# A change to a kernel

A Trainium2 kernel in Tile. Each change is traced through the code before it is run; then its result is given, and at the end why.

## The inputs

The reference program's inputs, by name, type and shape:

~~~text
x: float32 [4, 512, 512]
ctx_1024: float32 [4, 512, 256]
mask_BxS2_bf1: bool [4, 512]
L0_attn_Wq_w: float32 [512, 512]
L0_attn_Wq_b: float32 [512]
L0_attn_Wk_w: float32 [32, 512]
L0_attn_Wk_b: float32 [32]
L0_attn_Wv_w: float32 [32, 512]
L0_attn_Wv_b: float32 [32]
L0_xattn_Wq: float32 [128, 256]
L0_xattn_bq: float32 [128]
L0_xattn_Wk: float32 [128, 256]
L0_xattn_bk: float32 [128]
L0_ffn_gate_up_packed: int32 [2816, 64]
L0_ffn_gate_up_scales: float16 [4, 2816]
L0_ffn_down_packed: int32 [512, 176]
L0_ffn_down_scales: float16 [11, 512]
L1_attn_Wqkv_w: float32 [1536, 512]
L1_attn_Wqkv_b: float32 [1536]
L1_attn_out_w: float32 [512, 512]
L1_attn_out_b: float32 [512]
L1_xattn_Wq: float32 [512, 2048]
L1_xattn_Wk: float32 [256, 1024]
L1_xattn_Wv: float32 [256, 1024]
L1_xattn_Wo: float32 [2048, 512]
L1_ffn_Wr: float32 [32, 512]
L1_ffn_U: float32 [32, 512, 16]
L1_ffn_V: float32 [32, 16, 512]
L1_ffn_attr: float32 [32, 32]
L1_ffn_Wa: float32 [1, 32]
~~~

## The kernel

This version passes the check below. Parts that the changes do not touch are left out, as marked.

~~~python
import heapq
import math
from contextlib import ExitStack, nullcontext
import concourse.bass as bass
import concourse.tile as tile
from concourse import mybir
from concourse.masks import make_identity
from concourse._compat import with_exitstack
F32 = mybir.dt.float32
F32R = mybir.dt.float32r
F16 = mybir.dt.float16
BF16 = mybir.dt.bfloat16
U16 = mybir.dt.uint16
# ... lines 14 to 17 left out
AX = mybir.AxisListType
P = 128
NB = 4
S = 512
D = 512
QT = S // P
KC = D // P
NH = 16
HD = 32
HG = P // HD
CD = 256
CC = CD // P
FI = 1408
NI = FI // P
XH = 128
NS = 32
R = 16
LN_EPS = 1e-5
RMS_EPS = 1e-6
BIG = 1e30
# ... lines 38 to 44 stand in the diff
ADD0, ADD1 = 1, 0
BANKS = {"mm": 5, "sc": 2, "acc": 1}
Y = "acc", "mm", "mm", "mm"
TAGS = {"pj": "mm", "st": "mm"}
LN0, LN1 = 1.5, 1.5
SUMS = 6.5
# ... lines 51 to 62 stand in the diff
        self.tile, self.ops = tile, ops
    def _op(name):
        return lambda self, *a, **k: View(self.tile, self.ops + ((name, a, k),))
    __getitem__, rearrange, bitcast = _op("__getitem__"), _op("rearrange"), _op("bitcast")
    unsqueeze, to_broadcast = _op("unsqueeze"), _op("to_broadcast")
    def real(self):
        got = self.tile.real()
        for name, a, k in self.ops:
            got = getattr(got, name)(*a, **k)
        return got
    def dtype(self):
        got = self.tile.dtype
        for name, a, _ in self.ops:
            got = a[0] if name == "bitcast" else got
        return got
    def box(self):
        got = [(0, n) for n in self.tile.shape]
        for name, a, _ in self.ops:
            if name == "bitcast":
                continue
            if name == "__getitem__":
                for d, i in enumerate(a[0] if isinstance(a[0], tuple) else a):
                    if isinstance(i, slice):
                        lo, hi, _ = i.indices(self.tile.shape[d])
                    else:
                        lo, hi = i, i + 1
                    got[d] = lo, hi
            break
        return tuple(got)
class Tile_:
    def __init__(self, shape, dtype, make, key, cap):
        self.shape, self.dtype, self.make, self.key, self.cap = shape, dtype, make, key, cap
        self.got, self.seen, self.slot = None, [], None
    def real(self):
        if self.got is None:
            self.got = self.make(self.slot)
        return self.got
class Pool_:
    def __init__(self, pool, bufs, n):
        self.pool, self.bufs, self.n = pool, bufs, n
    def tile(self, shape, dtype, **k):
        tag = k.get("tag") or k["name"]
        def make(slot):
            where = {} if slot is None else {"tag": f"{tag}.{slot}", "bufs": 1}
            return self.pool.tile(list(shape), dtype, name=k["name"], **where)
        return View(Tile_(shape, dtype, make, (self.n, tag), k.get("bufs", self.bufs)))
class Task:
    def __init__(self, n, engine):
        self.n, self.engine, self.calls, self.preds, self.tiles = n, engine, [], set(), set()
        self.time = self.delay = 0.0
class Recorder:
    def __init__(self):
        self.tasks = []
        for e in ("tensor", "vector", "scalar", "gpsimd", "sync"):
            setattr(self, e, RecordedEngine(self, e))
    def add(self, engine, name, a, k):
        outs = [v for v in (a[0], k.get("accum_out")) if isinstance(v, View)]
        if name == "tensor_tensor_reduce":
# ... lines 121 to 129 stand in the diff
            self.tasks.append(t)
        t.calls.append((name, a, k))
        t.time, t.delay = cost(engine, name, outs, ins, k, len(t.calls))
        for views, w in ((ins, False), (outs, True)):
            for v in views:
                t.tiles.add(v.tile)
                box, keep = v.box(), []
                for b, u, uw in v.tile.seen:
                    meet = all(p < r and q < s for (p, s), (q, r) in zip(b, box))
                    if meet and (w or uw) and u is not t:
                        t.preds.add(u)
                    inside = all(q <= p and s <= r for (p, s), (q, r) in zip(b, box))
                    if not (w and inside):
                        keep.append((b, u, uw))
                keep.append((box, t, w))
                v.tile.seen = keep
class RecordedEngine:
    def __init__(self, rec, engine):
        self.rec, self.engine = rec, engine
    def __getattr__(self, name):
        return lambda *a, **k: self.rec.add(self.engine, name, a, k)
def width(v):
    n = 1
    for lo, hi in v.box()[1:]:
        n *= hi - lo
    return n
def cost(engine, name, outs, ins, k, nth):
    n = width((outs or ins)[0])
    narrow = any(v.dtype() in (U8, U16, F16, BF16) for v in (outs or ins)[:1])
    if engine == "sync" or name == "dma_start":
        lo, hi = (outs or ins)[0].box()[0]
        return 0.65, n * (hi - lo) * (2 if narrow else 4) / 360e3
    if engine == "tensor":
        f = ins[-1].dtype() == F32
# ... lines 164 to 174 stand in the diff
            return 0.04 + n * 0.00083, 0
        return 0.95 if n < 64 else 0.17 + n * 0.00206, 0
    if engine == "scalar":
        accum = k.get("accum_out") is not None
        return 0.05 + n * 0.00083 + 0.093 * max(extra, accum) + 0.135 * accum, 0
    if name == "reciprocal":
# ... lines 181 to 185 left out
    sb = all(v.tile.key[0] != "ps" for v in ins)
# ... lines 187 to 198 left out
def arrange(tasks):
    for t in tasks:
        t.left, t.next, t.start = len(t.preds), [], None
    for t in tasks:
        for p in t.preds:
            p.next.append(t)
    tags = {}
    for t in tasks:
        for tile in sorted(t.tiles, key=id):
            if tile.cap and not hasattr(tile, "users"):
                tile.users, tile.end = 0, 0.0
                tag = tags.setdefault(
                    tile.key, {"n": 0, "lo": 0, "got": set(), "free": [(0.0, i) for i in range(tile.cap)], "wait": []}
                )
                tile.at, tile.tag, tile.live = tag["n"], tag, False
# ... lines 214 to 220 left out
    events, due = [], set()
    def wake(t, e):
        ev = max(t, free[e]), e
        if ev not in due:
            due.add(ev)
            heapq.heappush(events, ev)
    def arm(t):
        est = 0.0
        for p in t.preds:
            est = max(est, p.end + LATENCY[p.engine].get(t.engine, 0.0))
        heapq.heappush(future[t.engine], (est, t.n, t))
        wake(est, t.engine)
    def room(t, now):
        for tile in t.tiles:
            if tile.cap and not tile.live:
                tag = tile.tag
                n = tile.at - tag["lo"] - sum(1 for g in tag["got"] if g < tile.at)
                if len(tag["free"]) <= n:
                    tag["wait"].append(t.engine)
                    return None
                at = sorted(tag["free"])[n if STRICT else 0][0]
# ... lines 242 to 245 left out
    def take(t, now):
# ... lines 247 to 251 left out
                tag["got"].add(tile.at)
# ... lines 253 to 261 left out
        if t.engine == "sync":
            dma["free"] = max(dma["free"], t.end + 0.65) + t.delay
            t.end = dma["free"] + 0.9
            dma["ends"].append(t.end)
            if len(dma["ends"]) >= 8:
                free["sync"] = max(free["sync"], dma["ends"][-8])
        for tile in t.tiles:
            if tile.cap:
                tile.users -= 1
                tile.end = max(tile.end, t.end)
                if not tile.users:
                    heapq.heappush(tile.tag["free"], (tile.end + SLOT, tile.slot))
                    for e in tile.tag["wait"]:
                        wake(tile.end + SLOT, e)
# ... lines 276 to 278 left out
            if not u.left:
                arm(u)
        wake(free[t.engine], t.engine)
# ... lines 282 to 288 stand in the diff
        if now < free[e]:
            continue
        while future[e] and future[e][0][0] <= now:
# ... lines 292 to 299 stand in the diff
            back.append((n, t))
        for b in back:
            heapq.heappush(ready[e], b)
        if got:
            take(got, now)
            done.append(got)
        elif future[e]:
            wake(future[e][0][0], e)
    assert len(done) == len(tasks), (len(done), len(tasks))
    return done
@with_exitstack
def decoder_kernel(ctx: ExitStack, tc: tile.TileContext, a: dict, out: bass.AP):
# ... lines 312 to 314 left out
    def pool(name, bufs, n=None, **k):
        return Pool_(ctx.enter_context(tc.tile_pool(name=name, bufs=bufs or 1, **k)), bufs, n or name)
    base = pool("base", None)
    small = pool("small", 4)
    wp = pool("weights", WBUFS)
    tp_ = pool("tiles", TBUFS)
# ... lines 321 to 329 stand in the diff
    nc.scalar.dma_start(mask8, a["mask_col"])
    scales16 = base.tile([P, 2 * NI * KC], F16, name="scales16")
    nc.scalar.dma_start(scales16, a["gu_cols"])
    scales = base.tile([P, 2 * NI * KC], F32, name="scales")
    ident = base.tile([P, P], F32, name="ident")
    make_identity(real, ident.real())
    identr = base.tile([P, P], F32R, name="identr")
    nc.vector.tensor_copy(identr, ident)
    ones = base.tile([P, HD], F32, name="ones")
# ... lines 339 to 346 left out
    nc.gpsimd.iota(desc_i, pattern=[[-1, NS]], base=NS, channel_multiplier=0)
    desc = base.tile([P, NS], F32, name="desc")
    nc.vector.tensor_copy(desc, desc_i)
# ... lines 350 to 355 stand in the diff
        for j, fn in enumerate(fns):
            clock["n"] += 1
            heapq.heappush(plan, (t0 + (t1 - t0) * (j + 0.5) / len(fns), clock["n"], fn))
    def after(dt, fn):
        put(clock["now"] + dt, clock["now"] + dt, [fn])
    def urgent(n):
        return tc.high_priority(n) if n else nullcontext()
    def f32(t):
        return t.bitcast(F32)
    def T(dt=F32, shape=(P, S), name="t"):
        return tp_.tile(list(shape), dt, tag="t", name=name)
    def pair(shape=(P, S), name="p"):
        return T(F32R, shape, name + "h"), T(F32R, shape, name + "l")
    def psum(tag):
        tag = TAGS.get(tag, tag)
        return ps.tile([P, S], F32, tag=tag, name=tag, bufs=BANKS[tag])
    def mm(dst, pairs, start=True, stop=True):
        for i, (l, r) in enumerate(pairs):
            nc.tensor.matmul(
                dst, lhsT=l, rhs=r, start=start and i == 0, stop=stop and i == len(pairs) - 1
            )
    def three(dst, pairs, start=True, stop=True):
        got = []
        for (lh, ll), (rh, rl) in pairs:
            got += [(lh, rh), (lh, rl), (ll, rh)]
        mm(dst, got, start, stop)
    def at(pr, *ix):
        return pr[0][ix], pr[1][ix]
    def split(pr, src, bias=None, dt=0.3):
        hi, lo = pr
        def high():
          with urgent(UH):
            if bias is None:
                nc.scalar.copy(hi, src)
            else:
                nc.scalar.activation(hi, src, AF.Identity, bias=bias)
        def low():
          with urgent(UL):
            if bias is None:
                nc.vector.tensor_tensor(lo, src, f32(hi), ALU.subtract)
            else:
                nc.vector.scalar_tensor_tensor(lo, src, bias, f32(hi), ALU.add, ALU.subtract)
        after(dt, high)
        after(dt + 0.7, low)
    def split_sbuf(pr, src, dt, act=False):
        hi, lo = pr
        after(dt, lambda: nc.scalar.copy(hi, src) if act else nc.vector.tensor_copy(hi, src))
        after(dt + 0.8, lambda: nc.gpsimd.tensor_tensor(lo, src, f32(hi), ALU.subtract))
    def inv_sqrt(dst, src):
        nc.gpsimd.tensor_tensor(dst, src, mhalf, ALU.pow)
    def add_to_x(t, src):
        nc.vector.tensor_tensor(x[:, t, :], x[:, t, :], src, ALU.add)
    tok = lambda t: slice(t * P, (t + 1) * P)
    ALL = slice(None)
    stored, early = {}, []
    def split_weight(key, src, cols, keep=True, act=False):
        w = wp.tile([P, 2, S], F32R, tag="w", name="w")
        st = T(name="ws")
        nc.sync.dma_start(st if cols is None else st.rearrange("p (c o) -> p c o", c=cols), src)
        split_sbuf((w[:, 0, :], w[:, 1, :]), st, 3.5, act)
        if keep:
            stored[key] = dram.tile([P, 2, S], F32R, name=f"scr_{len(stored)}")
            after(8, lambda: nc.sync.dma_start(f32(stored[key]), f32(w)))
        return w
    def weight(t, key, src, cols=None, keep=False):
        got = {}
        def load():
# ... lines 423 to 435 stand in the diff
        return parts
    def chunks(w):
        return w.rearrange("(c p) o -> p c o", p=P)
    def layernorm_T(t0, t1, b, before=None):
        st = {"hT": [None] * KC, "h": [None] * QT}
        def stats(t):
            if t == 0:
                st["mv"] = small.tile([P, QT, 2], F32, name="mv")
            s6 = small.tile([P, 6], F32, name="s6")
            nc.vector.bn_stats(s6, x[:, b * QT + t, :])
            nc.vector.bn_aggr(st["mv"][:, t, :], s6)
        def rstd():
            var = small.tile([P, QT], F32, name="var")
            nc.vector.tensor_scalar(var, st["mv"][:, :, 1], LN_EPS, None, ALU.add)
            st["rstd"] = small.tile([P, QT], F32, name="rstd")
# ... lines 451 to 461 left out
        def turn(c):
            tp = psum("pj")
            for t in range(QT):
                nc.tensor.transpose(tp[:, tok(t)], st["h"][t][:, c * P : (c + 1) * P], ident)
            st["hT"][c] = pair(name="hT")
            split(st["hT"][c], tp)
        m, n = t0 + (t1 - t0) * 0.45, t0 + (t1 - t0) * 0.7
        put(t0, m, [lambda t=t: stats(t) for t in range(QT)])
        put(m, m, [rstd])
        put(m + 0.1, n, [lambda t=t: norm(t) for t in range(QT)])
        put(n, t1, [lambda c=c: turn(c) for c in range(KC)])
        return st["hT"]
    def context(t, b):
        cT = []
        def load(c):
            st = T(name="cst")
            nc.sync.dma_start(st, a["ctxT"][c * P : (c + 1) * P, b * S : (b + 1) * S])
            pr = pair(name="cT")
            split_sbuf(pr, st, 3.5)
            cT.append(pr)
        put(t, t + 1, [lambda c=c: load(c) for c in range(CC)])
        return cT
    def project(t0, t1, w, hT, n, done, tag="pj"):
        pieces(t0, t1, n, lambda k: (w(k), at(hT[k])), done, tag)
    def pieces(t0, t1, n, operands, done, tag="pj", wide=False):
        got = {}
# ... lines 488 to 498 left out
        got = [T(F32R, name="stack") for _ in range(HG)]
# ... lines 500 to 504 left out
        for part in range(2):
# ... lines 506 to 511 left out
    def group(t0, per, u, keys, values, done, on_dve, lead):
        def score(h, t):
            if h == 0 and t == 0:
                u["nm"] = small.tile([P, QT, HG], F32, name="nm")
            sc = psum("sc")
            nc.tensor.matmul(
                sc, lhsT=u["qs"][h][0:M0, tok(t)], rhs=keys(h)[0:M0, :], start=True, stop=True
# ... lines 519 to 521 left out
                    nc.vector.tensor_reduce(u["nm"][:, t, h : h + 1], sc, AX.X, ALU.max, negate=True)
            after(0.3, most)
        def maxima():
            nm = u["nm"]
# ... lines 526 to 528 left out
            def turn():
                tag = TAGS.get("pj", "pj")
                tp = ps.tile([P, S], F32R, tag=tag, name="pjm", bufs=BANKS[tag])
                for t in range(QT):
                    nc.tensor.transpose(
                        tp[0 : 2 * HG, tok(t)],
                        nms[:, t, :, :].rearrange("p h j -> p (h j)"),
                        identr,
                    )
                mT = T(F32R, name="mT")
                after(0.3, lambda: nc.scalar.copy(mT[0 : 2 * HG, :], f32(tp)[0 : 2 * HG, :]))
                for h in range(HG):
                    after(
                        0.9,
                        lambda h=h: nc.sync.dma_start(
                            f32(u["qs"][h])[M0 : M0 + 2, :], f32(mT)[2 * h : 2 * h + 2, :]
                        ),
                    )
            after(1.2, turn)
        u["pT"], u["acc"] = {}, [None] * HG
        def exps(k, h):
# ... lines 550 to 562 left out
            def add():
                if k == 1:
                    u["acc"][h] = T(name="acc")
                first = u["pT"][0, h] if k == 1 else u["acc"][h]
                eng = nc.vector if k == QT - 1 and h < on_dve else nc.gpsimd
                eng.tensor_tensor(u["acc"][h], first, pT, ALU.add)
# ... lines 569 to 584 left out
        def sums():
            pd = psum("pj")
            rows = [u["acc"]] + [[u["pT"][QT - 1, h] for h in range(HG)]] * (on_dve < 0)
            for n, row in enumerate(rows):
                for h in range(HG):
                    nc.tensor.matmul(
                        pd[h * HD : (h + 1) * HD, :],
# ... lines 592 to 596 left out
            done(u["oT"], pd)
        put(
            t0 - lead[0] * per,
            t0 - lead[1] * per,
            [lambda h=h, t=t: score(h, t) for h in range(HG) for t in range(QT)],
        )
        put(t0 - lead[1] * per + 1, t0 - lead[1] * per + 1, [maxima])
        put(t0, t0 + per, [lambda k=k, h=h: exps(k, h) for k in range(QT) for h in range(HG)])
        for k in range(QT):
            e = t0 + per * (4 * k + 5.5) / 16
# ... lines 607 to 612 stand in the diff
    wkv = weight(-25, "kv0", chunks(a["wkv0"]), KC)
    for b in range(NB):
        tb = now + 4 * b * per - (A0 + 0.25) * per
        hT = layernorm_T(tb - (0.25 + LN0) * per, tb - 0.25 * per, b)
        kv = {}
        def turn_values(kv=kv):
            pv = psum("pj")[:, 0 : QT * HD].rearrange("p (k e) -> p k e", k=QT)
            for k in range(QT):
                nc.tensor.transpose(pv[:, k, :], kv["vT"][M0:P, tok(k)], ident[M0:P, M0:P])
            kv["v"] = small.tile([P, QT, HD], F32, name="v", bufs=2)
            nc.vector.tensor_copy(kv["v"], pv)
        def keys_values(pk, kv=kv, turn_values=turn_values):
            ks = kv["ks"] = T(F32R, name="ks")
            nc.gpsimd.memset(f32(ks)[M0:P, :], 1.0)
            nc.scalar.activation(ks[0:M0, :], pk[0:M0, :], AF.Identity, bias=cols[0:M0, 4:5])
            r = slice(HD, 2 * HD)
            after(
                0.8,
                lambda: nc.vector.scalar_tensor_tensor(
                    ks[r, :], pk[r, :], cols[r, 4:5], f32(ks)[r, :], ALU.add, ALU.subtract
# ... lines 633 to 635 left out
            nc.scalar.activation(
                kv["vT"][M0:P, :], pk[M0:P, :], AF.Identity, bias=cols[M0:P, 4:5]
            )
            after(2.5, turn_values)
        project(tb - 0.25 * per, tb, lambda k: wkv(slice(k * P, (k + 1) * P)), hT, KC, keys_values)
        for c in range(KC):
            t0 = now + (4 * b + c) * per
            u = {}
            def queries(pq, u=u, c=c):
                q = pair(name="q")
                split(q, pq, cols[:, c : c + 1], 2.5)
                u["qs"] = stacks(q, (0, 0, 1), 3.6)
            project(
                t0 - A0 * per - W0,
                t0 - A0 * per + W0,
                lambda k, c=c: wq0[k](slice(c * P, (c + 1) * P)),
                hT,
                KC,
                queries,
# ... lines 655 to 668 stand in the diff
                        nc.tensor.transpose(pon[:, tok(t)], oT[:, tok(t)], ident)
                    on = T(name="on")
                    def over():
                        nc.vector.tensor_tensor(
                            on.rearrange("p (g e) -> p g e", e=HD),
                            pon.rearrange("p (g e) -> p g e", e=HD),
                            rd.rearrange("p t h -> p (t h)")
                            .unsqueeze(2)
                            .to_broadcast([P, QT * HG, HD]),
                            ALU.mult,
                        )
                    def add():
                        xc = x[:, b * QT : (b + 1) * QT, c * P : (c + 1) * P]
                        nc.gpsimd.tensor_tensor(
                            xc, xc, on.rearrange("p (t e) -> p t e", t=QT), ALU.add
# ... lines 684 to 718 stand in the diff
            lambda: dve.tensor_scalar(
                w, w, shift, 0xF000, ALU.logical_shift_left, ALU.bitwise_and
            ),
            lambda: dve.tensor_scalar(f, w, 6, 0x3E00, ALU.logical_shift_right, ALU.bitwise_or),
            lambda: dve.tensor_scalar(g, fb, 0.25, -0.25, ALU.min, ALU.add),
# ... lines 724 to 790 stand in the diff
            if t % 2:
                nc.vector.tensor_copy(ys[t], y[t])
            else:
                nc.scalar.copy(ys[t], y[t])
        ss = small.tile([P, QT], F32, name="ss")
        rr = small.tile([P, QT], F32, name="rr")
        def square(t):
            sq = T(name="sq")
            nc.scalar.activation(sq, ys[t], AF.Square, accum_out=ss[:, t : t + 1])
        def root():
            ms = small.tile([P, QT], F32, name="ms")
            nc.vector.tensor_scalar(ms, ss, 1.0 / D, RMS_EPS / 256, ALU.mult, ALU.add)
            inv_sqrt(rr, ms)
        def add(t):
            xt = x[:, b * QT + t, :]
            nc.vector.scalar_tensor_tensor(xt, ys[t], rr[:, t : t + 1], xt, ALU.mult, ALU.add)
        for t in range(QT):
            after(1 + t, lambda t=t: square(t))
            after(8 + t, lambda t=t: add(t))
# ... lines 810 to 816 stand in the diff
        y = {}
        for i in range(NI):
            t0 = tb + i * per
            st = {}
            def silu(pg, st=st):
                st["g"] = T(name="sg")
                nc.scalar.activation(st["g"], pg, AF.Silu, scale=4.0)
            def times(pu, st=st):
                hm = T(name="hm")
                nc.vector.tensor_tensor(hm, st["g"], pu, ALU.mult)
# ... lines 827 to 883 stand in the diff
    def load_bias():
        bias_row["t"] = T(name="outb")
        nc.sync.dma_start(bias_row["t"], a["outb"].to_broadcast([P, D]))
    put(now - 3.2 * per, now - 3.2 * per, [load_bias])
    for b in range(NB):
        tb = now + 4 * b * per - (A1 + 0.2) * per
        hT = layernorm_T(tb - LN1 * per, tb, b)
        def add_bias(t, b=b):
            xt = x[:, b * QT + t, :]
            nc.gpsimd.tensor_tensor(xt, xt, bias_row["t"], ALU.add)
        put(tb + 0.1 * per, tb + 2 * per, [lambda t=t, f=add_bias: f(t) for t in range(QT)])
        wv = [
            weight(
                tb + (0.9 + 0.1 * c) * per,
                ("v1", c),
                a["wqkv1"][c * P : (c + 1) * P, 2 * D : 3 * D],
                keep=True,
            )
            for c in range(KC)
# ... lines 903 to 917 left out
        for c in range(KC):
            t0 = now + (4 * b + c) * per
            u = {}
            for j in range(2):
                n0 = j * D + c * P
                w = weight(
# ... lines 924 to 927 left out
                    keep=True,
# ... lines 929 to 947 left out
            def normalise(w, pd, c=c, oT=oT):
                rd = T(name="rdT")
# ... lines 950 to 974 left out
        for t in range(QT):
            to = te + 0.7 * per * (t + 0.5) / QT
            pieces(
# ... lines 978 to 981 left out
                lambda po, t=t, b=b: add_to_x(b * QT + t, po),
            )
    now += 16 * per
    per = PER_X1
    now += GAP_X1
    for b in range(NB):
        tb = now + NH * b * per
        cT = context(tb - 3.2 * per, b)
        hT = layernorm_T(tb - 1.9 * per, tb - 1.1 * per, b)
# ... lines 991 to 997 left out
        for g in range(4):
            tg = tb + 4 * g * per
            kv = {"k": [None] * 2, "v": [None] * 2}
            wk = weight(
# ... lines 1002 to 1005 left out
                keep=True,
            )
            wv = weight(
# ... lines 1009 to 1012 left out
                keep=True,
# ... lines 1014 to 1043 left out
            for i in range(4):
                h = 4 * g + i
                t0 = tg + i * per
                wq = weight(
# ... lines 1048 to 1051 left out
                    keep=True,
# ... lines 1053 to 1065 left out
                def score(t, u=u, kv=kv, i=i, mk=mk):
                    sc = psum("sc")
                    three(sc, [(at(u["q"], ALL, tok(t)), at(kv["k"][i // 2]))])
                    pe = u["pe"][t] = T(name="pe")
                    nm = small.tile([P, 1], F32, name="nmc", bufs=6)
# ... lines 1071 to 1075 left out
                    den = small.tile([P, 1], F32, name="denc", bufs=6)
# ... lines 1077 to 1080 left out
                def scale(t, u=u):
                    rec = small.tile([P, 1], F32, name="recc", bufs=6)
# ... lines 1083 to 1085 left out
                def turn(k, u=u):
                    tp = psum("st")
                    for t in range(QT):
                        nc.tensor.transpose(
                            tp[:, tok(t)], u["pe"][t][:, k * P : (k + 1) * P], ident
                        )
                    u["pT"][k] = pair(name="pT")
                    split(u["pT"][k], tp)
# ... lines 1094 to 1114 left out
            wo = [
                weight(
# ... lines 1117 to 1119 left out
                    keep=True,
# ... lines 1121 to 1123 left out
            def project_out(t, b=b, oT=oT, wo=wo):
                po = psum("pj")
# ... lines 1126 to 1129 left out
    per = PER_R1
    now += GAP_R1
    r1 = {}
    def prepare():
# ... lines 1134 to 1145 left out
        wr = r1["wr"] = tuple(
            small.tile([P, KC, NS], F32R, name=f"wr{j}", bufs=1) for j in range(2)
# ... lines 1148 to 1160 left out
    def slots(name):
        return small.tile([P, QT, NS], F32, name=name, bufs=2)
# ... lines 1163 to 1173 left out
    for b in range(NB):
        t0 = now + b * per
        hT = layernorm_T(t0 - 2.1 * per, t0 - 1.5 * per, b)
# ... lines 1177 to 1187 left out
        def gates(u=u):
# ... lines 1189 to 1191 left out
            sc = slots("scn")
# ... lines 1193 to 1195 left out
            o1 = first_max(sc, m1, "o1")
# ... lines 1197 to 1215 left out
        def inner(t, u=u, hT=hT):
            pu = psum(("acc", "st")[t % 2])
            three(pu, [(at(hT[c], ALL, tok(t)), wu[c]()) for c in range(KC)])
            gu = u["gu"][t] = T(name="gu")
# ... lines 1220 to 1225 left out
        def turn(c, u=u):
            tp = psum("st")
            for t in range(QT):
                nc.tensor.transpose(tp[:, tok(t)], u["gu"][t][:, c * P : (c + 1) * P], ident)
            u["gT"][c] = pair(name="gT")
            split(u["gT"][c], tp)
        def outer(t, u=u, b=b):
            po = psum("pj")
# ... lines 1234 to 1243 left out
    for key, src, c in early:
# ... lines 1245 to 1255 left out
    done = arrange(nc.tasks)
# ... lines 1257 to 1266 left out
def _layout(i):
# ... lines 1268 to 1276 left out
    got = {
        "x": i["x"],
        "ctxT": i["ctx_1024"].reshape(NB * S, CD).T,
        "mask_row": mask,
        "mask_col": mask.reshape(NB * QT, P).T,
        "cols": np.concatenate(
# ... lines 1283 to 1290 left out
        ),
        "outb": i["L1_attn_out_b"][None],
        "wq0": i["L0_attn_Wq_w"].T,
# ... lines 1294 to 1300 stand in the diff
        "wqkv1": i["L1_attn_Wqkv_w"].T,
        "wout1": i["L1_attn_out_w"].T,
        "xwq1": i["L1_xattn_Wq"],
# ... lines 1304 to 1307 left out
        "wu1": i["L1_ffn_U"].transpose(1, 0, 2).reshape(D, NS * R),
        "wrv1": i["L1_ffn_V"].reshape(NS * R, D),
# ... lines 1310 to 1326 left out
~~~

## The check

Each version is built for the chip and then run in the instruction-level simulator with its race detector on. The run must end, and the outputs must be finite and agree with the reference within bounds. A version can fail by a data race, a semaphore race, a deadlock, NaN or inf, wrong values, a read of memory that it has not written, or a refusal by the build. The simulator fills memory that was never written with NaN and refuses most reads of bytes that still belong to an earlier tile. Tile gives a tile its slot at its first write; tiles of one tag take their slots in the order in which the code first writes them, while other ready work may be reordered; a deadlock over slots is found when the kernel is built.

## Change 1, to the kernel above

~~~diff
--- before.py
+++ after.py
@@ -38,7 +38,8 @@
 TBUFS = 57
 WBUFS = 11
 START = 45.0
-PER_L0, PER_X0, PER_FF, PER_F1, PER_L1, PER_X1, PER_R1 = 16.5, 19.5, 7.8, 6.1, 22.5, 13.5, 25.0
+DQ = 100.0
+PER_L0, PER_X0, PER_F1, PER_L1, PER_X1, PER_R1 = 16.5, 12.5, 6.1, 22.5, 13.5, 25.0
 GAP_FF, GAP_L1, GAP_X1, GAP_R1 = 2.0, 14.0, 20.0, 50.0
 A0, A1 = 2.8, 2.2
 BL0, BL1 = (2.0, 1.0), (1.5, 0.6)
@@ -51,12 +52,17 @@
 OUT1 = 2.4
 UM, UE, UH, UL = 0, 0, 0, 0
 STRICT = False
+WARM = 0
+LOOK = {"tensor": 99999, "vector": 99999, "scalar": 99999, "gpsimd": 99999, "sync": 99999}
+T_X0, PER_A0 = 10.0, 60.0
+EARLY = "v1", "qk1", "o1"
+ACT_JIT = True
+EVAC = "AA01"
 PIN = "tensor", "vector", "scalar", "gpsimd", "sync"
 DEBUG = None
 W0, W1, WV, WO = 5.0, 0, 0, 0
-ACT_EARLY = True
+ACT_EARLY = False
 LEAD_FF = 8.0
-LEAD_DQ = 18.0
 M0 = 96
 class View:
     def __init__(self, tile, ops=()):
@@ -121,9 +127,10 @@
             outs.append(a[-1])
         ins = [v for v in a[1:] + tuple(k.values()) if isinstance(v, View)]
         ins = [v for v in ins if not any(v is o for o in outs)]
-        q0 = outs[0].box()[0][0] if name == "matmul" else 0
+        q0, q1 = outs[0].box()[0] if outs else (0, 0)
         last = self.tasks[-1] if self.tasks else None
-        if q0 and last.engine == "tensor":
+        beside = name == "matmul" and q1 - q0 == HD and last and last.engine == "tensor"
+        if beside and outs[0].tile in last.tiles:
             t = last
         else:
             t = Task(len(self.tasks), engine)
@@ -164,11 +171,11 @@
         if name == "transpose":
             return n * (2 if f else 1) / 2400 + 0.002, 0
         if nth > 1 or f:
-            return 0.854 + 0.025 * nth, 0
+            n = n / 2400 * (4 if f else 1)
+            return n + 0.025 * nth + (nth - 1) // 4 * n, 0
         return n / 2400 * (1 if n >= 256 else 4) + 0.002, 0
     if ins:
         n = min(n, width(ins[0])) if name == "reciprocal" else max(n, width(ins[0]))
-    n = min(n, 512)
     extra = sum(width(v) == 1 for v in ins[1:]) + (k.get('accum_out') is not None) * 0
     if engine == "gpsimd":
         if name == "memset":
@@ -282,7 +289,7 @@
     for t in tasks:
         if not t.left:
             arm(t)
-    done = []
+    done, low = [], 0
     while events:
         now, e = heapq.heappop(events)
         due.remove((now, e))
@@ -292,8 +299,14 @@
             _, n, t = heapq.heappop(future[e])
             heapq.heappush(ready[e], (n, t))
         back, got = [], None
+        while low < len(tasks) and tasks[low].start is not None:
+            low += 1
         while ready[e]:
             n, t = heapq.heappop(ready[e])
+            if n > low + LOOK[e]:
+                back.append((n, t))
+                wake(now + 0.3, e)
+                break
             if room(t, now):
                 got = t
                 break
@@ -321,9 +334,8 @@
     dram = pool("scratch", None, space=bass.MemoryType.DRAM)
     ps = pool("ps", 1, space=PSUM)
     x = base.tile([P, NB * QT, D], F32, name="x")
-    for b in range(NB):
-        for t in range(QT):
-            nc.sync.dma_start(x[:, b * QT + t, :], a["x"][b, t * P : (t + 1) * P, :])
+    for t in range(QT):
+        nc.sync.dma_start(x[:, t, :], a["x"][0, t * P : (t + 1) * P, :])
     cols = base.tile([P, 19], F32, name="cols")
     nc.scalar.dma_start(cols, a["cols"])
     mask8 = base.tile([P, NB * QT], U8, name="mask8")
@@ -350,6 +362,10 @@
     nc.vector.tensor_copy(scales, scales16)
     maskf = base.tile([P, NB * QT], F32, name="maskf")
     nc.vector.tensor_copy(maskf, mask8)
+    if WARM:
+        wm = View(Tile_((P, S), F32, lambda slot: ps.pool.tile([P, S], F32, name="warm", tag="sc.0", bufs=1), ("ps", "warm"), None))
+        for n in range(WARM):
+            nc.tensor.matmul(wm[:, 0:P], lhsT=ident, rhs=ident, start=True, stop=True)
     plan = []
     clock = {"now": 0.0, "n": 0}
     def put(t0, t1, fns):
@@ -423,13 +439,10 @@
             if key in stored:
                 got["w"] = wp.tile([P, 2, S], F32R, tag="w", name="w")
                 nc.sync.dma_start(f32(got["w"]), f32(stored[key]))
-            elif key[0] == "ff":
-                got["w"] = wp.tile([P, 2, S], F32R, tag="w", name="w")
-                dequant(key[1], key[2], got["w"])
             else:
-                got["w"] = split_weight(key, src, cols, keep)
+                got["w"] = split_weight(key, src, cols, keep, act=ACT_JIT and keep)
         put(t, t, [load])
-        if keep:
+        if keep and key[0] in EARLY:
             early.append((key, src, cols))
         def parts(sl=ALL):
             return got["w"][:, 0, sl], got["w"][:, 1, sl]
@@ -607,6 +620,63 @@
             put(e, e, [lambda k=k: weigh(k)])
         e = t0 + per + SUMS
         put(e, e, [sums])
+    for b in range(1, NB):
+        put(
+            -12 + b,
+            -12 + b,
+            [
+                lambda b=b: nc.sync.dma_start(
+                    x[:, b * QT : (b + 1) * QT, :], a["x"][b].rearrange("(t p) d -> p t d", p=P)
+                )
+            ],
+        )
+    mixing = {}
+    wx = weight(T_X0 - 5, ("x0",), chunks(a["wx0"]), CC)
+    for b in range(NB):
+        t0 = T_X0 + b * PER_A0
+        cT = context(t0 - 4, b)
+        u = {"qk": [None] * 2, "at": [None] * QT}
+        def both(pq, j, u=u):
+            u["qk"][j] = pair(name="qk")
+            split(u["qk"][j], pq, cols[:, 5 + j : 6 + j], 1.3)
+        for j in range(2):
+            project(
+                t0 + 1.5 * j,
+                t0 + 1.5 * j,
+                lambda k, j=j: wx(slice(k * 2 * P + j * P, k * 2 * P + (j + 1) * P)),
+                cT,
+                CC,
+                lambda pq, j=j, both=both: both(pq, j),
+            )
+        def energies(t, u=u):
+            sc = psum("sc")
+            three(sc, [(at(u["qk"][0], ALL, tok(t)), at(u["qk"][1]))])
+            nm = small.tile([P, 1], F32, name="nmx")
+            e = u["at"][t] = T(name="at")
+            den = small.tile([P, 1], F32, name="den")
+            rec = small.tile([P, 1], F32, name="rec")
+            after(
+                0.5, lambda: nc.vector.tensor_reduce(nm, sc, AX.X, ALU.max, negate=True)
+            )
+            after(
+                1.3, lambda: nc.scalar.activation(e, sc, AF.Exp, bias=nm, accum_out=den)
+            )
+            after(2.2, lambda: nc.vector.reciprocal(rec, den))
+            after(2.4, lambda: nc.vector.tensor_scalar(e, e, rec, None, ALU.mult))
+        def turn(k, u=u, b=b):
+            tp = psum("st")
+            for t in range(QT):
+                nc.tensor.transpose(tp[:, tok(t)], u["at"][t][:, k * P : (k + 1) * P], ident)
+            aT = pair(name="aT")
+            split(aT, tp)
+            mixing[b, k] = dram.tile([P, 2, S], F32R, name=f"mix_{b}_{k}")
+            for e in range(2):
+                after(
+                    2 + e,
+                    lambda e=e: nc.sync.dma_start(f32(mixing[b, k])[:, e, :], f32(aT[e])),
+                )
+        put(t0 + 4.5, t0 + 7.5, [lambda t=t, f=energies: f(t) for t in range(QT)])
+        put(t0 + 10, t0 + 13, [lambda k=k, f=turn: f(k) for k in range(QT)])
     now = START
     per = PER_L0
     wq0 = [weight(-24 + c, ("q0", c), a["wq0"][c * P : (c + 1) * P, :]) for c in range(KC)]
@@ -655,14 +725,15 @@
             )
             def turn_back(oT, pd, b=b, c=c):
                 dT = T(name="dT")
+                d4 = T(name="d4")
                 after(1.0, lambda: nc.scalar.copy(dT, pd))
+                after(1.6, lambda: nc.sync.dma_start(d4[0:HG, :], dT[0:P:HD, :]))
                 rd = small.tile([P, QT, HG], F32, name="rd")
                 def sums_back():
-                    pdn = psum("pj")
+                    pdn = psum("pj")[:, 0 : QT * HG].rearrange("p (t h) -> p t h", t=QT)
                     for t in range(QT):
-                        nc.tensor.transpose(pdn[:, tok(t)], dT[:, tok(t)], ident)
-                    ds = pdn.rearrange("p (t h e) -> p t h e", t=QT, h=HG)[:, :, :, 0]
-                    after(0.5, lambda: nc.vector.reciprocal(rd, ds))
+                        nc.tensor.transpose(pdn[:, t, :], d4[0:HG, tok(t)], ident[0:HG, 0:HG])
+                    after(0.5, lambda: nc.vector.reciprocal(rd, pdn))
                 def weighted_back():
                     pon = psum("pj")
                     for t in range(QT):
@@ -684,35 +755,36 @@
                         )
                     after(0.8, over)
                     after(1.8, add)
-                after(2.5, sums_back)
-                after(3.2, weighted_back)
+                after(4.5, sums_back)
+                after(4.6, weighted_back)
             group(
                 t0, per, u, lambda h, kv=kv: kv["ks"], lambda h, k, kv=kv: kv["v"][:, k, :], turn_back, ADD0, BL0
             )
     now += 16 * per
-    def dequant(i, j, r):
-        w = T(U16, name="dw")
-        sc = T(F16, name="dsc")
-        if j < 2:
-            o = slice(j * FI + i * P, j * FI + (i + 1) * P)
-            for c in range(KC):
-                nc.sync.dma_start(
-                    w[:, c * P : (c + 1) * P],
-                    a["gu_packed"][c * HD : (c + 1) * HD, o]
-                    .unsqueeze(1)
-                    .to_broadcast([HD, 4, P]),
-                )
+    def dequant(i, down):
+        w = T(U16, (P, 2 * S), name="dw")
+        if down:
+            n = slice(0, S)
             nc.sync.dma_start(
-                sc.rearrange("p (c o) -> p c o", c=KC),
-                a["gu_scales"][:, o].unsqueeze(0).to_broadcast([P, KC, P]),
-            )
+                w[:, n],
+                a["dn_packed"][i * HD : (i + 1) * HD, :].unsqueeze(1).to_broadcast([HD, 4, D]),
+            )
+            sc = T(F16, name="dsc")
+            nc.sync.dma_start(sc, a["dn_scales"][i : i + 1, :].to_broadcast([P, D]))
         else:
-            nc.sync.dma_start(
-                w,
-                a["dn_packed"][i * HD : (i + 1) * HD, :].unsqueeze(1).to_broadcast([HD, 4, D]),
-            )
-            nc.sync.dma_start(sc, a["dn_scales"][i : i + 1, :].to_broadcast([P, D]))
-        f, g, v = T(U16, name="df"), T(BF16, name="dg"), T(name="dv")
+            n = slice(0, 2 * S)
+            for j in range(2):
+                for c in range(KC):
+                    nc.sync.dma_start(
+                        w[:, j * S + c * P : j * S + (c + 1) * P],
+                        a["gu_packed"][
+                            c * HD : (c + 1) * HD, j * FI + i * P : j * FI + (i + 1) * P
+                        ]
+                        .unsqueeze(1)
+                        .to_broadcast([HD, 4, P]),
+                    )
+        f, g = T(U16, (P, 2 * S), name="df"), T(BF16, (P, 2 * S), name="dg")
+        w, f, g = w[:, n], f[:, n], g[:, n]
         fb = f.bitcast(BF16)
         dve = nc.vector
         steps = [
@@ -724,67 +796,39 @@
             lambda: dve.tensor_tensor(g, fb, g, ALU.add),
             lambda: dve.tensor_scalar(w, w, 0x8000, None, ALU.bitwise_and),
             lambda: dve.tensor_tensor(w, w, g.bitcast(U16), ALU.bitwise_or),
-            lambda: dve.tensor_tensor(v, w.bitcast(BF16), sc, ALU.mult),
         ]
-        for n, step in enumerate(steps):
-            after(5 + 0.9 * n, step)
-        after(12, lambda: nc.scalar.copy(r[:, 0, :], v))
-        after(
-            13, lambda: nc.gpsimd.tensor_tensor(r[:, 1, :], v, f32(r)[:, 0, :], ALU.subtract)
-        )
-        if j == 2:
-            stored["ff", i, 2] = dram.tile([P, 2, S], F32R, name=f"ff_{i}")
-            after(17, lambda: nc.sync.dma_start(f32(stored["ff", i, 2]), f32(r)))
-            return
-        if j == 0:
-            stored["gu", i] = dram.tile([P, 2, S], F32R, name=f"gu_{i}")
-        plain = T(F32R, name="plain")
-        after(12.5, lambda: nc.scalar.copy(plain, w.bitcast(BF16)))
-        after(16, lambda: nc.sync.dma_start(f32(stored["gu", i])[:, j, :], f32(plain)))
+        for k, step in enumerate(steps):
+            after(5 + 0.9 * k, step)
+        key = "dn" if down else "gu", i
+        stored[key] = dram.tile([P, 2, S], F32R, name=f"{key[0]}_{i}")
+        r = {}
+        def parts():
+            r["r"] = wp.tile([P, 2, S], F32R, tag="w", name="w")
+            if down:
+                v = T(name="dv")
+                dve.tensor_tensor(v, w.bitcast(BF16), sc, ALU.mult)
+                nc.scalar.copy(r["r"][:, 0, :], v)
+                nc.gpsimd.tensor_tensor(r["r"][:, 1, :], v, f32(r["r"])[:, 0, :], ALU.subtract)
+            else:
+                nc.scalar.copy(r["r"].rearrange("p j o -> p (j o)"), w.bitcast(BF16))
+        after(11, parts)
+        after(13, lambda: nc.sync.dma_start(f32(stored[key]), f32(r["r"])))
     per = PER_X0
-    wx = weight(now - 1.9 * per, "x0", chunks(a["wx0"]), CC)
     for b in range(NB):
         t0 = now + b * per
-        cT = context(t0 - 1.7 * per, b)
-        u = {"qk": [None] * 2, "at": [None] * QT, "aT": [None] * QT}
-        def both(pq, j, u=u):
-            u["qk"][j] = pair(name="qk")
-            split(u["qk"][j], pq, cols[:, 5 + j : 6 + j])
-        for j in range(2):
-            project(
-                t0 - (1.35 - 0.15 * j) * per,
-                t0 - (1.2 - 0.15 * j) * per,
-                lambda k, j=j: wx(slice(k * 2 * P + j * P, k * 2 * P + (j + 1) * P)),
-                cT,
-                CC,
-                lambda pq, j=j, both=both: both(pq, j),
-            )
-        def energies(t, u=u):
-            sc = psum("sc")
-            three(sc, [(at(u["qk"][0], ALL, tok(t)), at(u["qk"][1]))])
-            nm = small.tile([P, 1], F32, name="nmx")
-            nc.vector.tensor_reduce(nm, sc, AX.X, ALU.max, negate=True)
-            e = u["at"][t] = T(name="at")
-            den = small.tile([P, 1], F32, name="den")
-            nc.scalar.activation(e, sc, AF.Exp, bias=nm, accum_out=den)
-            rec = small.tile([P, 1], F32, name="rec")
-            nc.vector.reciprocal(rec, den)
-            nc.vector.tensor_scalar(e, e, rec, None, ALU.mult)
-        def turn(k, u=u):
-            tp = psum("st")
-            for t in range(QT):
-                nc.tensor.transpose(tp[:, tok(t)], u["at"][t][:, k * P : (k + 1) * P], ident)
-            u["aT"][k] = pair(name="aT")
-            split(u["aT"][k], tp)
-        put(t0 - 0.9 * per, t0 - 0.5 * per, [lambda t=t, f=energies: f(t) for t in range(QT)])
-        put(t0 - 0.25 * per, t0 + 0.05 * per, [lambda k=k, f=turn: f(k) for k in range(QT)])
-        hT = layernorm_T(t0 - 0.6 * per, t0 - 0.1 * per, b)
-        def mix(t, u=u, b=b, hT=hT):
+        aT = [None] * KC
+        def load(k, aT=aT, b=b):
+            aT[k] = pair(name="aT")
+            for e in range(2):
+                nc.sync.dma_start(f32(aT[k][e]), f32(mixing[b, k])[:, e, :])
+        put(t0 - 0.9 * per, t0 - 0.3 * per, [lambda k=k, f=load: f(k) for k in range(KC)])
+        hT = layernorm_T(t0 - 1.3 * per, t0 - 0.05 * per, b)
+        def mix(t, b=b, hT=hT, aT=aT):
             po = psum(("acc", "st")[t % 2])
-            three(po, [(at(hT[c], ALL, tok(t)), at(u["aT"][c])) for c in range(KC)])
-            add_to_x(b * QT + t, po)
-        put(t0 + 0.2 * per, t0 + 0.95 * per, [lambda t=t, f=mix: f(t) for t in range(QT)])
-    now += NB * per
+            three(po, [(at(hT[c], ALL, tok(t)), at(aT[c])) for c in range(KC)])
+            after(2.4, lambda: add_to_x(b * QT + t, po))
+        put(t0, t0 + per, [lambda t=t, f=mix: f(t) for t in range(QT)])
+    now += NB * per + 2
     def rms_add(b, y):
         ys = [T(name="y") for _ in range(QT)]
         for t in range(QT):
@@ -810,7 +854,7 @@
         after(6, root)
     ff0 = now
     for b in range(NB):
-        per = PER_F1 if b else PER_FF
+        per = PER_F1
         tb = now
         now += NI * per + GAP_FF
         hT = layernorm_T(tb - 14, tb - 2, b)
@@ -827,57 +871,49 @@
                 hs = st["hs"] = pair(name="hs")
                 after(1.0, lambda: nc.scalar.copy(hs[0], hm))
                 after(1.6, lambda: nc.gpsimd.tensor_tensor(hs[1], hm, f32(hs[0]), ALU.subtract))
-            if b == 0:
-                ws = [
-                    weight(t0 + (0, 0.5, 1.6)[j] * per - LEAD_DQ, ("ff", i, j), None)
-                    for j in range(3)
-                ]
-                wd = ws[2]
-                for j in range(2):
-                    project(
-                        t0 + j * per / 2,
-                        t0 + (j + 1) * per / 2,
-                        lambda k, w=ws[j]: w(slice(k * P, (k + 1) * P)),
-                        hT,
-                        KC,
-                        (silu, times)[j],
-                        tag=("sc", "pj")[j],
-                    )
-            else:
-                wgu = weight(t0 - LEAD_FF, ("gu", i), None)
-                wd = weight(t0 + 1.6 * per - LEAD_FF, ("ff", i, 2), None)
-                def part(j, c, w=wgu, i=i, st=st, hT=hT, silu=silu, times=times):
-                    p = psum(("sc", "pj")[c % 2])
-                    vals = w(slice(c * P, (c + 1) * P))[j]
-                    mm(p, [(vals, hT[c][0]), (vals, hT[c][1])])
-                    n = (j * NI + i) * KC + c
-                    s = scales[:, n : n + 1]
-                    if c == 0:
-                        st[j] = T(name="gu")
-                    def scaled():
-                        if c == 0:
-                            nc.scalar.activation(st[j], p, AF.Copy, scale=s)
-                        else:
-                            nc.vector.scalar_tensor_tensor(
-                                st[j], p, s, st[j], ALU.mult, ALU.add
-                            )
-                    after(0.4, scaled)
-                    if c == KC - 1:
-                        after(1.2, lambda: (silu, times)[j](st[j]))
-                put(
-                    t0,
-                    t0 + per,
-                    [lambda j=j, c=c, f=part: f(j, c) for c in range(KC) for j in range(2)],
-                )
+            wgu = weight(t0 - LEAD_FF, ("gu", i), None)
+            wd = weight(t0 + 1.6 * per - LEAD_FF, ("dn", i), None)
+            def part(j, c, w=wgu, i=i, st=st, hT=hT, silu=silu, times=times):
+                p = psum(("sc", "pj")[c % 2])
+                vals = w(slice(c * P, (c + 1) * P))[j]
+                mm(p, [(vals, hT[c][0]), (vals, hT[c][1])])
+                n = (j * NI + i) * KC + c
+                s = scales[:, n : n + 1]
+                way = EVAC[c]
+                if way == "A":
+                    st[j, c] = T(name="gu")
+                def scaled():
+                    if way == "A":
+                        nc.scalar.activation(st[j, c], p, AF.Copy, scale=s)
+                    else:
+                        to = st[j, int(way)]
+                        nc.vector.scalar_tensor_tensor(to, p, s, to, ALU.mult, ALU.add)
+                after(0.4, scaled)
+                if c == KC - 1:
+                    if EVAC.count("A") == 2:
+                        one, two = (st[j, n] for n in range(KC) if EVAC[n] == "A")
+                        after(
+                            1.2,
+                            lambda: nc.gpsimd.tensor_tensor(one, one, two, ALU.add),
+                        )
+                    after(1.2, lambda: (silu, times)[j](st[j, 0]))
+            put(
+                t0,
+                t0 + per,
+                [lambda j=j, c=c, f=part: f(j, c) for c in range(KC) for j in range(2)],
+            )
             def outer(t, i=i, st=st, w=wd, y=y):
                 if i == 0:
                     y[t] = psum(Y[t])
                 three(y[t], [(at(st["hs"], ALL, tok(t)), w())], i == 0, i == NI - 1)
-            o = t0 + (OUT1 if b else 1.6) * per
+            o = t0 + OUT1 * per
             put(o, o + per, [lambda t=t, f=outer: f(t) for t in range(QT)])
-        f = tb + (NI + (OUT1 if b else 1.6)) * per + 0.1
+        f = tb + (NI + OUT1) * per + 0.1
         put(f, f, [lambda b=b, y=y: rms_add(b, y)])
-    ff_rest = ff0 + NI * PER_FF, now - 40
+    ff_rest = ff0 + NI * per, now - 40
+    for i in range(NI):
+        t = DQ + (ff0 + NI * per - 45 - DQ) * i / NI
+        put(t, t, [lambda i=i: dequant(i, False), lambda i=i: dequant(i, True)])
     per = PER_L1
     now += GAP_L1
     bias_row = {}
@@ -1294,7 +1330,6 @@
         "wkv0": np.concatenate([kw, kw, kw, i["L0_attn_Wv_w"].T], axis=1),
         "wx0": np.concatenate([i["L0_xattn_Wq"].T, i["L0_xattn_Wk"].T], axis=1),
         "gu_packed": halves(i["L0_ffn_gate_up_packed"]).T,
-        "gu_scales": i["L0_ffn_gate_up_scales"],
         "gu_cols": i["L0_ffn_gate_up_scales"].reshape(KC, 2 * NI, P).transpose(2, 1, 0).reshape(P, -1),
         "dn_packed": halves(i["L0_ffn_down_packed"]).T,
         "dn_scales": i["L0_ffn_down_scales"],
~~~

### Trace

1. The diff in order.
   - Constants: PER_FF and LEAD_DQ go. DQ, WARM, LOOK, T_X0=10.0, PER_A0=60.0, EARLY, ACT_JIT and EVAC arrive. PER_X0 becomes 12.5.
   - `Recorder.add`: a 32-row matmul joins the last task only when it shares the output tile.
   - `cost`: timing only. `arrange`: a LOOK window.
   - `x` loads: batch 0 up front, batches 1–3 through the plan.
   - WARM matmuls, off at 0.
   - `weight`: the dequant branch goes, `act` is passed, and EARLY filters `early`.
   - New block: cross-attention maps for layer 0, from ctx alone, written to DRAM `mixing`.
   - `turn_back`: a DMA of four rows into `d4`, then small transposes.
   - `dequant`: 1024-wide U16 tiles, stored under ("gu", i) and ("dn", i).
   - X0: loads `mixing` and mixes.
   - FF: one path for all batches, with EVAC accumulators.
   - Layout: `gu_scales` removed.

2. Task merge. Do the `sums` matmuls still order correctly? A merged call's predecessors are tasks recorded earlier, and `u is not t` drops itself. `outs` may be empty for a DMA to `out`, and `if outs else (0, 0)` covers that. LOOK at 99999 lies past any plausible task count; even if it bit, it would only delay a task.

3. `x` loads. Batch b is recorded at -12+b, so batch 3 at -9. The L0 layernorm of batch 1 starts at tb - 1.75·16.5, with tb = 45 + 66 - 50.3 = 60.7, hence about 31.8. Every load is recorded before its reads.

4. `turn_back`. `dT` is written at +1.0, `d4[0:HG, :]` at +1.6 from rows 0, 32, 64 and 96. The transposes at +4.5 read `d4[0:HG, tok(t)]` ([4,128]) with `ident[0:HG, 0:HG]` and write [128,4] pieces of a 16-column bank slice, all F32. `rd` is written at +5.0 and used at 4.6+0.8 = +5.4. The DMA's partition step sits in dim 0, where the Trainium skill says a DMA takes its partition from. Row h lands in column h, as `(t h)` in `over` expects.

5. `dequant`. U16 [P,1024] is 2048 bytes, the same as F32 [P,512], so tag `t` does not grow. The six steps run at 5.0 to 9.5, `parts` at 11 and the store at 13. With now = 45+264 = 309, ff0 = 309+50+2 = 361. Item 0 is at 100; item 10 is at 100 + 283.1·10/11 = 357.4, stored at about 370.4. Its gu load is at 361+61-8 = 414. Item 0 loads at 353, long after 113. Every key exists in `stored` before its load.

6. FF with EVAC "AA01". c=0 and c=1 write `st[j,0]` and `st[j,1]`; c=2 and c=3 add into them. For c=3, `scaled` is at +0.4, the GpSimd add at +1.2, and silu at the same time with a higher plan number. GpSimd reads SBUF tiles only. No fault found here.

7. The new block's weights. `weight(T_X0 - 5, ("x0",), ...)` loads at 5. `split_sbuf` with 3.5 writes hi at 8.5 and lo at 5+3.5+0.8 = 9.3. The first projection is at 10.0, so `wx` is written first by 0.7.

8. The new block's context, b=0, t0 = 10. `cT = context(t0 - 4, b)` calls `put(t, t + 1, ...)` with t=6 and two functions. `put` places function j at t0 + (t1-t0)(j+0.5)/2, giving c=0 at 6.25 and c=1 at 6.75. Each load calls `split_sbuf(pr, st, 3.5)`: hi at +3.5, lo at +4.3.
   - c=0: hi 9.75, lo 10.55.
   - c=1: hi 10.25, lo 11.05.

   When are they read? `project(t0 + 1.5 * j, t0 + 1.5 * j, ...)` with j=0 starts and ends at 10.0. Its operands are `at(hT[k])` with hT = cT, that is both halves of each pair. The products are hi·hi, hi·lo and lo·hi if it goes through `three`. At 10.0 only cT[0] hi has been recorded as written; cT[0] lo and both halves of cT[1] have not.

9. Does `pieces` push the reads later? Its body is left out. Other call sites agree with reads at the times handed to it: wx is ready at 9.3 for 10.0, and the kv projection spans tb-0.25·per to tb just behind the last `turn`. The removed X0 block gave 0.35·19.5 = 6.8 between context and projection, above the 5.05 needed (0.75+4.3); the new one gives 4.0. For j=1 at 11.5 everything is written. A hidden delay of at least 1.05 would be needed for j=0, and nothing printed hints at one.

10. Could the scheduler repair the order? `add` makes predecessors from accesses seen so far. A read recorded first gets no edge to the later write; the write instead gets an edge to the read. `arrange` therefore puts the matmul ahead of the `vector`/`gpsimd` write on every schedule. `take` would take a slot for a `t` tile whose first access is a read, so the matmul reads bytes that tile never wrote, perhaps those of an earlier tile in the slot. Batches 1–3 repeat it at 70, 130 and 190, with the same 4.0 gap.

11. Remaining: `mixing`. The last turn is before 10+180+13 = 203, with stores 2–3 later; the first load is after 309-11.25 = 297. The X0 layernorm of batch 3 starts at 346.5-16.25 = 330.25, while the last L0 add is near 309+6.5+4.6+1.8 = 321.9. Both close. Tag `t` has 57 slots. A rough count while L0, one map and one dequant overlap near 130 gives about 52; the hidden lines prevent an exact sum.

12. Weighing: the early reads of `cT` at 10.0 against writes at 10.25, 10.55 and 11.05 are certain if `pieces` keeps its given times. NaN would be the symptom only if the simulator let the read through. The forecast is a refused read of tile memory not yet written.

Verdict before the run: it reads memory that it has not written, or goes out of bounds (chance of passing: 10 in 100).

### Result

The version read memory that it had not written, or went out of bounds.

~~~text
RuntimeError: Attempt to read data for sbuf tensor cTl_298 (id: 73) accessed memory that's uninitialized
~~~

## Trying a fix

Steps 8 and 10 found it: `cTl_298` is a low half of the pair `cT`, read by the batch 0 projection at 10.0 but recorded as written only at 10.55. The repair must put both chunks' low halves before the j=0 projection that reads them, in every batch.

~~~diff
--- before.py
+++ after.py
@@ -635,5 +635,5 @@
     for b in range(NB):
         t0 = T_X0 + b * PER_A0
-        cT = context(t0 - 4, b)
+        cT = context(t0 - 5.5, b)
         u = {"qk": [None] * 2, "at": [None] * QT}
         def both(pq, j, u=u):
~~~

For batch 0 the loads move to 4.75 and 5.25, and the low halves to 9.05 and 9.55, before 10.0; other batches keep this margin. The `cT` tiles live up to 1.5 longer among 57 slots, a small added pressure. A larger risk is hidden: `EARLY` drops keys outside its three names, so first uses of other kept weights now need 4.3 of lead, which left-out calls set. A pass is somewhat likelier than not. Chance of passing: 66 in 100.

The patched version passed the check.

The pass confirms that loading the context 1.5 earlier clears the refused read, and that no later fault in the tried order stops the check; the patched version was not run on a chip. It cures the fault by recording the writes before the reads and adds no wait by hand. The change stays whole; the `cT` tiles may hold slots longer. That `cTl_298` belongs to batch 0 and its first chunk, hence 10.55, rests partly on left-out lines of `pieces`.

## Why change 1 failed

The rule comes from the code: `add` draws edges only to accesses already in `v.tile.seen`, so a read recorded before the write gets no edge to it, and the write is placed after the read. Plan times set that order, and at equal times the plan number does. Before the change, the 6.8 between context and projection, above the 5.05 needed, protected these lines. A chip would be harmed too (not run): the matmul would take whatever bytes lay in the slot, with no wait for the write.

The trace in hindsight. The forecast was right by the real cause. Steps 8 and 10 decided it. One false figure: step 11, "309-11.25 = 297"; the value is 297.75, and the first load lands near 298.7, still after 203. Steps 9 and 11 lean on left-out lines: `pieces` keeping its given times, and the rough slot count of 52. The message agrees with the first; the slot count stays unconfirmed as a figure, though the patched version, which asks for the same tiles with the context ones 1.5 earlier, passed.

To carry over. When plan times or `after` delays change, check for each read that the writes of the bytes it takes (load time plus every `after` delay, the lo half included) are recorded before it; here a recorder makes edges only to earlier-recorded accesses.
